# A change to a kernel

A Trainium2 kernel in raw Bass. Each change is traced through the code before it is run; then its result is given, and at the end why.

## The inputs

From the reference program:

~~~python
kernel_name = 'mk_conv_attn_hybrid_d2_conv_nchw128_r2_0a0b21'
~~~

The reference program's inputs, by name, type and shape:

~~~text
x: float32 [8, 64, 32, 32]
L0_conv_w_off1: float32 [18, 64, 3, 3]
L0_conv_b_off1: float32 [18]
L0_conv_w_dc1: float32 [64, 64, 3, 3]
L0_conv_g1: float32 [64]
L0_conv_beta1: float32 [64]
L0_conv_m1: float32 [64]
L0_conv_v1: float32 [64]
L0_conv_w_off2: float32 [18, 64, 3, 3]
L0_conv_b_off2: float32 [18]
L0_conv_w_dc2: float32 [64, 64, 3, 3]
L0_conv_g2: float32 [64]
L0_conv_beta2: float32 [64]
L0_conv_m2: float32 [64]
L0_conv_v2: float32 [64]
L1_attn_Wq: float32 [512, 64]
L1_attn_Wk: float32 [512, 64]
L1_attn_Wv: float32 [512, 64]
L1_attn_Wu: float32 [64, 512]
L1_attn_bu: float32 [64]
L1_ffn_gate_w: float32 [32, 64]
L1_ffn_gate_b: float32 [32]
L1_ffn_weight1: float32 [32, 65, 256]
L1_ffn_weight2: float32 [32, 257, 64]
~~~

## The kernel

This version passes the check below. Parts that the changes do not touch are left out, as marked.

~~~python
import concourse.bass as bass
from concourse import mybir
from contextlib import ExitStack
import numpy as np
F32 = mybir.dt.float32
F16 = mybir.dt.float16
BF16 = mybir.dt.bfloat16
I32 = mybir.dt.int32
U16 = mybir.dt.uint16
ALU = mybir.AluOpType
ACT = mybir.ActivationFunctionType
AX = mybir.AxisListType
NIMG, C, H, W = 8, 64, 32, 32
PAIRS = NIMG // 2
P = 128
PIX = H * W
TAPS = 9
NOFF = 2 * TAPS
PADR, PADC = 1, 1
HP, WP = H + 2 * PADR, W + 2 * PADC
BANK = 512
EPS_BN = 1e-5
REACH = 2
HALVES, HALF_ROWS = 2, H // 2
HALF_PIX = HALF_ROWS * W
TILE_ROWS, TILE_COLS = 4, 8
TR, TC = H // TILE_ROWS, W // TILE_COLS
WIN_ROWS, WIN_COLS = TILE_ROWS + 2 * REACH, TILE_COLS + 2 * REACH
GUARD = 4
# ... lines 30 to 33 left out
UNIT_ROWS = TILE_ROWS
PLACES = UNIT_ROWS * W
UNITS = [(row, ky) for row in range(H // UNIT_ROWS) for ky in range(3)]
PITCH = W + WIN_COLS - TILE_COLS + REACH + 2
# ... lines 38 to 40 left out
def group_rows(g, axis):
    return slice(32 * (2 * g + axis), 32 * (2 * g + axis) + ROWS_OFF)
def half_of(pair, g):
    return g ^ (pair // 2)
def source_half(cv, pair, g):
    half = g if cv.k else half_of(pair, g)
    return slice(C * half, C * half + C)
# ... lines 48 to 50 left out
class Unit:
    def __init__(self, u, strips_before):
# ... lines 53 to 61 left out
        self.before = strips_before
        for k, strip in enumerate(self.strips):
# ... lines 64 to 112 left out
def offset_at(row, tap, r):
    half, row = divmod(UNIT_ROWS * row, HALF_ROWS)
    return (TAPS * half + tap) * HALF_PIX + (row + r) * W
def columns_pe(nc, m, cv, bank, u, part):
    row, ky = UNITS[u]
    places = UNIT_ROWS * WIN_COLS
    for c in (2 * part, 2 * part + 1):
        for g in range(2):
            rows = group_rows(g, 1)
            at = offset_at(row, 3 * ky, 0) + TILE_COLS * c
            last = nc.tensor.matmul(
                ap(m.ps[:, bank + g, c % 2 * places:], [[2 * places, 3], [WIN_COLS, UNIT_ROWS], [1, WIN_COLS]]),
                m.sel[rows, c, :], ap(m.off_flat[rows, at:], [[HALF_PIX - 2, 3], [W, UNIT_ROWS], [1, WIN_COLS]]),
                start=True, stop=True, skip_group_check=True)
    last.then_inc(cv.filled, 1)
def rows_pe(nc, m, cv, bank, u, strips):
    row, ky = UNITS[u]
    for strip in strips:
        for g in range(2):
            rows = group_rows(g, 0)
            at = offset_at(row, 3 * ky, strip.first)
            last = nc.tensor.matmul(
                ap(m.ps[:, bank + g, 3 * W * (strip.at % UNIT_ROWS):], [[W, 3], [3 * W, strip.n], [1, W]]),
                m.sel[rows, strip.tile_row, :], ap(m.off_flat[rows, at:], [[HALF_PIX, 3], [W, strip.n], [1, W]]),
                start=True, stop=True, skip_group_check=True)
    last.then_inc(cv.filled, 1)
def final_pe(nc, m, cv, bank, row, k):
    for tap in range(TAPS):
        for p in (k, k + 2):
            for g in range(2):
                half = half_of(p, g)
                rows = slice(C * half, C * half + C)
                last = nc.tensor.matmul(m.ps[C * g:C * g + C, bank + p // 2, 0:PLACES], cv.w_dc[rows, tap, :],
                                        m.sampled[rows, row % 2, p, tap, :], start=(tap == 0),
                                        stop=(tap == TAPS - 1 and cv.k == 0), skip_group_check=True)
    if cv.k:
        for p in (k, k + 2):
            for g in range(2):
                rows = source_half(m.convs[0], p, g)
                last = nc.tensor.matmul(
                    m.ps[C * g:C * g + C, bank + p // 2, 0:PLACES].rearrange("p (r c) -> p r c", c=W),
                    m.identity[rows, rows], image_rows(m.convs[0].src, p, row)[rows, :, :], start=False, stop=True,
                    skip_group_check=True)
    last.then_inc(cv.filled, 1)
def image_rows(src, pair, row):
    return src[:, pair, :].rearrange("p (r c) -> p r c", c=WP)[
        :, PADR + UNIT_ROWS * row:PADR + UNIT_ROWS * (row + 1), PADC:PADC + W]
def stage_pool(nc, m, tile_row):
    for pr in range(PAIRS):
        last = nc.gpsimd.tensor_copy(m.stage[:, tile_row % 2, :, pr, :].rearrange("p a (r c) -> p a r c", c=TILE_COLS),
                                     image_rows(m.convs[1].src, pr, tile_row).rearrange("p r (a c) -> p a r c", c=TILE_COLS))
# ... lines 164 to 166 left out
        last = nc.tensor.transpose(m.ps[:, bank, c * P:(c + 1) * P],
                                   m.stage[:, tile_row % 2, c, :, :].rearrange("p i n -> p (i n)"), m.identity[:, :])
    return last
def sampler_pe(nc, pe, m, cv):
    def item_pe(n):
# ... lines 172 to 176 left out
        bank = ring_banks(n)
        if item[0] == "x":
            if item[1:] == (3 * HALF_ROWS // UNIT_ROWS, 0):
# ... lines 180 to 192 left out
    def sample(unit, strip, c):
# ... lines 194 to 197 left out
        for j in range(PAIRS):
            for g in range(2):
                half = half_of(j, g)
                out = m.ps[C * half:C * half + C, j, strip.first * PITCH + TILE_COLS * c + 4:]
                places = strip.n * WIN_COLS
                last = nc.tensor.matmul(
# ... lines 204 to 206 left out
                    start=(strip is unit.strips[0] and c == 0), stop=True, skip_group_check=True)
# ... lines 208 to 212 left out
    pe.wait_ge(cv.off_ready, 8)
    if cv.k:
        pe.wait_ge(m.turned, TR)
    for unit in cv.plan.units:
# ... lines 217 to 221 left out
        for k, (strip, c) in enumerate(groups):
# ... lines 223 to 230 left out
def take(copy, m, cv, unit, j):
    return copy(ap(m.sampled[:, unit.row % 2, j, 3 * unit.ky, :], [[TAPS * PLACES, 2], [W, 3 * UNIT_ROWS], [1, W]]),
                ap(m.ps[:, j, 4:], [[BANK, 2], [PITCH, 3 * UNIT_ROWS], [1, W]]))
# ... lines 234 to 243 left out
    hy = ap(m.hy[:, unit.u % 2, g, strip.at * HAT_ROW:], [[TILE_COLS, 3 * TC], [HAT_ROW, strip.n], [1, WIN_COLS]])
# ... lines 245 to 250 left out
def sampler_act(nc, act, m, cv):
    def item_act(n):
        item = cv.plan.items[n]
        bank = ring_banks(n)
# ... lines 255 to 267 left out
        if item[0] == "x":
            n = X_HATS // 6
            nc.scalar.activation(ap(m.hx[:, u % 2, 0, n * item[2]:], [[X_HATS, 2], [2 * n, 3], [1, n]]),
                                 ap(m.ps[:, bank, :], [[BANK, 2], [n, 3], [1, n]]), ACT.Abs).then_inc(cv.emptied, 1)
        else:
            strips = cv.plan.units[u].y_items[item[2]]
            n_rows = sum(strip.n for strip in strips)
            nc.scalar.activation(ap(m.hy[:, u % 2, 0, strips[0].at * HAT_ROW:], [[Y_HATS, 2], [HAT_PITCH, 3 * n_rows], [1, W]]),
                                 ap(m.ps[:, bank, :], [[BANK, 2], [W, 3 * n_rows], [1, W]]), ACT.Abs
# ... lines 277 to 328 left out
def weighted_all(nc, pe, m, cv, count, tile_row, part, ky):
    if count >= RING:
        pe.wait_ge(cv.all_emptied, count - RING + 2)
    for col in (2 * part, 2 * part + 1):
        for j in range(4):
            for g in range(2):
                image = IMAGES[g][j]
                rows = source_half(cv, j, g)
                last = nc.tensor.matmul(
                    m.ps[32 * j:32 * j + 32, FIRST_BANK + (count + g) % RING, (col % 2) * 192:(col % 2) * 192 + 192],
                    m.tiled[rows, tile_row, image // 2, col, :], cv.w_dc[rows, 3 * ky:3 * ky + 3, :], start=True, stop=True, skip_group_check=True)
                if col % 2 and j == 3:
                    last.then_inc(cv.all_filled, 1)
def distances_all(nc, pe, m, cv, count, h, tap, axis, version):
    if count >= RING:
        pe.wait_ge(cv.all_emptied, count - RING + 2)
    for g in range(2):
        rows = group_rows(g, axis)
        nc.tensor.matmul(m.ps[:, FIRST_BANK + (count + g) % RING, :], m.sel[rows, version, :],
                         m.off[rows, h, tap, :], start=True, stop=True,
                         skip_group_check=True).then_inc(cv.all_filled, 1)
def all_pe(nc, pe, m, cv):
    count, n = 0, 0
    pe.wait_ge(cv.moved[1], MOVES)
    pe.wait_ge(cv.off_ready, 8)
# ... lines 354 to 356 left out
    for h in range(HALVES):
        for bank in range(PAIRS):
            if h:
                pe.wait_ge(cv.finished, 2 * bank + 2)
            nc.tensor.matmul(m.ps[:, bank, :], m.zeros[:, 0:P], m.zeros[:, :], start=True, stop=True,
                             skip_group_check=True)
        for tap in range(TAPS):
# ... lines 364 to 369 left out
            for col in range(TC):
                distances_all(nc, pe, m, cv, count, h, tap, 1, col)
                count += 2
                for tile_row in range(TR):
# ... lines 374 to 377 left out
                    for j in range(4):
                        for g in range(2):
                            image = IMAGES[g][j]
                            last = nc.tensor.matmul(
                                m.ps[C * (image % 2):C * (image % 2) + C, image // 2, :],
                                m.y[32 * j:32 * j + 32, g, tile_row, col, kx * C:(kx + 1) * C],
                                m.s_all[32 * j:32 * j + 32, n % ALL_SLOTS, g, :],
                                start=False, stop=True, skip_group_check=True)
                    last.then_inc(cv.sampled, 1)
        for pr in range(PAIRS if cv.k else 0):
            for g in range(2):
                rows = source_half(m.convs[0], pr, g)
                src = m.convs[0].src[rows, pr, :].rearrange("p (r c) -> p r c", c=WP)
                last = nc.tensor.matmul(m.ps[C * g:C * g + C, pr, :].rearrange("p (r c) -> p r c", c=W),
                                        m.identity[rows, rows],
                                        src[:, PADR + HALF_ROWS * h:PADR + HALF_ROWS * (h + 1), PADC:PADC + W],
                                        start=False, stop=True, skip_group_check=True)
        if cv.k:
            last.then_inc(cv.summed, 1)
    for tile_row in range(0 if cv.k else TR):
        if tile_row == 0:
            pe.wait_ge(cv.all_emptied, count)
        if tile_row >= 2:
            pe.wait_ge(m.turned, tile_row - 1)
        pe.wait_ge(m.staged, PAIRS * (tile_row + 1))
        turn_pe(nc, m, ring_banks(tile_row), tile_row).then_inc(cv.summed, 1)
def all_pool(nc, pool, m, cv):
    if cv.k:
        pool.wait_ge(m.turned, TR)
# ... lines 407 to 413 stand in the diff
                                  image_rows(cv.src, pr, tile_row).rearrange("p r (a c) -> p a r c", c=TILE_COLS)
                                  ).then_inc(cv.tiled, 1)
    if cv.k == 0:
        pool.wait_ge(cv.finished, FINALS)
        for tile_row in range(TR):
            if tile_row >= 2:
                pool.wait_ge(cv.summed, tile_row - 1)
            stage_pool(nc, m, tile_row)
def all_act(nc, act, m, cv):
    count, n = 0, 0
    for h in range(HALVES):
        for tap in range(TAPS):
            if tap % 3 == 0:
                if n:
                    act.wait_ge(cv.sampled, n)
                for tile_row in range(TR):
                    for part in range(2):
                        for g in range(2):
                            act.wait_ge(cv.all_filled, count + 1)
                            dst = m.y[:, g, tile_row, 2 * part:2 * part + 2, :]
                            nc.scalar.copy(dst.rearrange("p a n -> p (a n)"), ring_bank(m, count)[:, 0:384]
                                           ).then_inc(cv.all_emptied, 1)
                            count += 1
            for col in range(TC):
                if n:
                    act.wait_ge(cv.s_ready[0], 2 * n)
# ... lines 440 to 456 left out
        for pr in range(PAIRS):
# ... lines 458 to 461 left out
def all_dve(nc, dve, m, cv):
    count, n, made = 0, 0, 0
    for h in range(HALVES):
        for tap in range(TAPS):
            if tap % 3 == 0:
                count += 4 * TR
            for col in range(TC):
                for g in range(2):
                    count += 1
                    dve.wait_ge(cv.all_emptied, count)
                    hat = m.hx_all[:, g, :]
                    nc.vector.tensor_scalar(hat, hat, 1.0, 1.0, ALU.min, ALU.subtract).then_inc(cv.hats, 1)
                    made += 1
                for tile_row in range(TR):
                    n += 1
                    if n > ALL_SLOTS:
                        dve.wait_ge(cv.sampled, n - ALL_SLOTS)
                    for g in range(2):
                        count += 1
                        dve.wait_ge(cv.all_emptied, count)
                        hat = m.hy_all[:, g, :]
                        nc.vector.tensor_scalar(hat, hat, 1.0, 1.0, ALU.min, ALU.subtract).then_inc(cv.hats, 1)
                        made += 1
                        dve.wait_ge(cv.hats, made)
                        nc.vector.tensor_tensor(m.s_all[:, n % ALL_SLOTS, g, :], hat, m.hx_all[:, g, :], ALU.mult
                                                ).then_inc(cv.s_ready[0], 1)
# ... lines 488 to 500 stand in the diff
                for g in range(2):
# ... lines 502 to 530 stand in the diff
        nc.vector.tensor_copy(m.parts[:, bank, 1, :], o).then_inc(cv.split, 1)
# ... lines 532 to 537 stand in the diff
            sp.wait_ge(cv.split, 3 * (2 * half + g + 1))
            for j in range(4):
                sp.dma_start(cv.scratch[half, g, :, j, :, :].rearrange("k t n -> t k n"),
                             m.parts[32 * j:32 * j + NOFF, 2 * half + g, :, :]).then_inc(cv.bounced[half][g], 16)
        for g in range(2):
            sp.wait_ge(cv.bounced[half][g], 64)
            for axis in range(2):
                r = 32 * (2 * g + axis)
                sp.dma_start(m.off[r:r + ROW_COORD, half, :, :],
                             cv.scratch[half, g, :, :, TAPS * axis:TAPS * (axis + 1), :].rearrange("k j t n -> (k j) t n")
                             ).then_inc(cv.moved[half], 16)
MOVES = 4 * 16
CONV1_LOADS = 16 * 10
HEADS, WINDOW, TQ = 8, 32, 32
HG = 2
H4 = HEADS // HG
KEYS = TQ + WINDOW
TILES = P // TQ
BLOCKS = PIX // P
EPS_LN = 1e-5
STATS = 2 * PIX // P
MASK_SCALE, MASKED = 32768.0, -65504.0
class Attention:
    pass
class Experts:
    pass
class LayerNorm:
    pass
def norm_pe(nc, pe, m, ln, beside):
    for pr in range(PAIRS):
# ... lines 568 to 572 left out
        for b in range(PIX // P):
            last = nc.tensor.transpose(m.ps[:, 4 * (pr % 2) + b // 4, b % 4 * P:(b % 4 + 1) * P],
                                       m.tokens[:, pr, b * P:(b + 1) * P], m.identity[:, :])
        last.then_inc(ln.turned, 1)
    for pr in range(PAIRS):
# ... lines 578 to 586 left out
def norm_act(nc, act, m, ln, beside):
# ... lines 588 to 594 left out
    for stage in range(PAIRS + 1):
        if stage in beside:
            beside[stage]()
        pr = stage
        if pr < PAIRS:
            act.wait_ge(ln.squares_summed, pr + 1)
            nc.scalar.activation(ln.rstd[:, pr, :], ln.squares[:, pr, :], ACT.Sqrt, bias=m.eps_ln[:, 0:1],
# ... lines 602 to 604 left out
        pr = stage - 1
# ... lines 606 to 609 left out
def norm_dve(nc, dve, m, ln):
    def over_channels(stat):
        return stat.rearrange("p (b a) -> p b a", a=2).unsqueeze(3).to_broadcast([P, PIX // P, 2, C])
    def centre(pr):
# ... lines 614 to 616 left out
        nc.vector.tensor_reduce(ln.mean[:, pr, :].rearrange("p (b a) -> p b a", a=2), turned, AX.X, ALU.add
# ... lines 618 to 624 left out
    def variance(pr):
        dve.wait_ge(ln.squared, pr + 1)
        nc.vector.tensor_reduce(ln.squares[:, pr, :].rearrange("p (b a) -> p b a", a=2),
                                ln.square[:, pr % 2, :, :].rearrange("p b (a c) -> p b a c", a=2), AX.X, ALU.add
# ... lines 629 to 633 left out
    for pr in range(PAIRS):
# ... lines 635 to 641 left out
    for pr in range(PAIRS):
# ... lines 643 to 650 left out
SPAN = WINDOW + P
# ... lines 652 to 654 left out
def attention_pe(nc, pe, m, at):
    def queries(i, b, carry=None):
# ... lines 657 to 659 left out
        for h in range(H4):
            for image in range(2):
                rows = slice(C * image, C * image + C)
                if carry is not None and (h, image) == (H4 - 1, 1):
                    carry()
                last = nc.tensor.matmul(m.ps[:, image, h * P:(h + 1) * P], at.a_heads[rows, h, :],
                                        at.window[rows, b % 4, WINDOW:SPAN], start=True, stop=True)
                if h == H4 - 1:
                    last.then_inc(at.g_in_psum, 1)
    def scores(i, b, carry=None):
# ... lines 670 to 673 left out
        for hg in range(HG):
            rows = slice(TQ * hg, TQ * hg + TQ)
            nc.tensor.matmul(m.ps[:, 2 + hg, :], m.spread_q[rows, :], m.mask[rows, :], start=True, stop=False,
                             skip_group_check=True)
        for image in range(2):
            for j in range(TILES):
                first = (image * TILES + j % 2 * 2 + j // 2) * KEYS
                for hg in range(HG):
                    rows = slice(C * hg, C * hg + C)
# ... lines 683 to 685 left out
                    last = nc.tensor.matmul(m.ps[:, 2 + hg, first:first + KEYS], at.g[rows, b % 2, image, j, :],
                                            keys[rows, b % 4, j * TQ:j * TQ + KEYS], start=False, stop=True,
                                            skip_group_check=True)
# ... lines 689 to 715 left out
    def values(b, image):
        for odd in range(2):
            first = (image * 2 + odd) * P
            for hg in range(HG):
                k = odd * HG + hg
                for late in range(2):
                    rows = slice(KEYS * late, KEYS * late + KEYS)
                    last = nc.tensor.matmul(m.ps[C * hg:C * hg + C, 5 + late, first:first + P],
                                            at.xw[rows, b % 2, odd, C * image:C * image + C],
                                            at.pt[rows, image, k * P:(k + 1) * P], start=True, stop=True,
                                            skip_group_check=True)
        last.then_inc(at.z_in_psum, 1)
    def project_values(i, b):
# ... lines 729 to 733 left out
        for h in range(H4):
            for image in range(2):
                last = nc.tensor.matmul(m.ps[C * image:C * image + C, 7, 0:P],
                                        at.b_heads[:, h, :], z[:, image, h, :, :], start=(h == 0), stop=(h == H4 - 1),
                                        skip_group_check=True)
# ... lines 739 to 819 left out
def attention_dve(nc, dve, m, at):
    bank = m.ps[:, 2:4, :].rearrange("p a (g k) -> p a g k", k=KEYS)
    def block(b):
        return at.p[:, b % SLOTS_P, :, :, :, :].rearrange("p h a o (l k) -> p h (a o l) k", k=KEYS)
    def less_max(i, b):
        st = at.stats[:, b % SLOTS_P, :, :, :]
        dve.wait_ge(at.scores_in_psum, i * BODY + b + 1)
        nc.vector.tensor_reduce(st[:, 0, :, :], bank, AX.X, ALU.max).then_inc(at.max_ready, 1)
        dve.wait_ge(at.max_ready, i * BODY + b + 1)
        nc.vector.tensor_tensor(block(b), bank, st[:, 0, :, :].unsqueeze(3).to_broadcast([P, 2, TILES * HG, KEYS]),
                                ALU.subtract).then_inc(at.shifted, 1)
    def sums(i, b):
        st = at.stats[:, b % SLOTS_P, :, :, :]
        dve.wait_ge(at.exp_ready, i * BODY + b + 1)
        nc.vector.tensor_reduce(st[:, 1, :, :], block(b), AX.X, ALU.add).then_inc(at.sum_ready, 1)
# ... lines 835 to 842 left out
    def join(i, b):
        dve.wait_ge(at.projected, i * BODY + b + 2)
        halves = m.tokens[:, :, :].rearrange("p a (h n) -> p (a h) n", n=BODY * P)
# ... lines 846 to 873 left out
def attention_pool(nc, pool, m, at):
    def windows(b):
# ... lines 876 to 879 left out
        cols = slice(b % BLOCKS * P, b % BLOCKS * P + SPAN)
        nc.gpsimd.tensor_copy(at.window[:, b % 4, :], at.xh[:, b // BLOCKS, cols]).then_inc(at.windows_ready, 1)
        for image in range(2):
            there, here = slice(C * (1 - image), C * (1 - image) + C), slice(C * image, C * image + C)
# ... lines 884 to 887 left out
            nc.gpsimd.tensor_copy(at.swapped[there, b % 4, :], at.xh[here, b // BLOCKS, cols]
# ... lines 889 to 902 left out
EXPERTS, TOPK, HID = 32, 8, 256
LEFT_OUT = -3.0e38
GROUPS = NIMG * EXPERTS // P
PER_GROUP = NIMG // GROUPS
# ... lines 907 to 912 left out
def experts_pe(nc, pe, m, ex):
    def logits(group):
        pe.wait_ge(ex.ln.normed, 2 * group + 2)
        pe.wait_ge(ex.ln.centred, 3 + group)
        for half in range(2):
            for pr in (2 * group, 2 * group + 1):
                last = nc.tensor.matmul(m.ps[2 * EXPERTS * (pr % 2):2 * EXPERTS * (pr % 2 + 1), 4 * group + half, :],
                                        m.w_gate[:, :], ex.ln.xh[pr][:, half * BANK:(half + 1) * BANK],
# ... lines 921 to 933 left out
    for g in range(GROUPS):
        for c in range(CHUNKS):
            for k in range(PER_GROUP):
                b = PER_GROUP * g + k
                last = nc.tensor.matmul(m.ps[EXPERTS * k:EXPERTS * (k + 1), POOLED, g * C:(g + 1) * C],
                                        ex.pt[:, c, b * EXPERTS:(b + 1) * EXPERTS],
                                        ex.xt[:, c, b // 2, (b % 2) * C:(b % 2 + 1) * C],
                                        start=(c == 0), stop=(c == CHUNKS - 1), skip_group_check=True)
# ... lines 942 to 944 left out
        last = nc.tensor.transpose(m.ps[0:C, POOLED_TURNED, g * P:(g + 1) * P], ex.pooled_rows[:, g * C:(g + 1) * C],
                                   m.identity[:, :])
# ... lines 947 to 949 left out
    for e in range(EXPERTS):
        q, k = divmod(e, SIDE)
        last = nc.tensor.matmul(m.ps[ROWS * k:ROWS * (k + 1), HIDDEN_BANKS[q // 2], q % 2 * HID:(q % 2 + 1) * HID],
                                ex.pooled[0:C + 1, e, :], ex.w1[0:C + 1, e, :], start=True, stop=True,
                                skip_group_check=True)
# ... lines 955 to 962 left out
    for e in range(EXPERTS):
# ... lines 964 to 966 left out
        for part in range(MH):
            last = nc.tensor.matmul(m.ps[ROWS * k:ROWS * (k + 1), ANSWER, q * C:(q + 1) * C],
                                    ex.hidden[:, q // 2, q % 2 * MH + part, k, :], ex.w2[part][:, e, :],
                                    start=(part == 0), stop=(part == MH - 1), skip_group_check=True)
# ... lines 971 to 973 left out
        last = nc.tensor.transpose(m.ps[0:C, ANSWER_TURNED[q // 4], q % 4 * P:(q % 4 + 1) * P],
                                   ex.answer_rows[:, q * C:(q + 1) * C], m.identity[:, :])
# ... lines 976 to 978 left out
        last = nc.tensor.transpose(m.ps[:, ANSWERS, g * C:(g + 1) * C], ex.answer[0:C, g * P:(g + 1) * P],
                                   m.identity[0:C, 0:C])
    last.then_inc(ex.answers_in_psum, 1)
    pe.wait_ge(ex.answer_sb, 1)
    for pr in range(PAIRS):
        if pr >= 2:
            pe.wait_ge(ex.joined, 2 * (pr - 1))
        for half in range(2):
            for image in range(2):
                b = 2 * pr + image
                rows = slice(EXPERTS * (b % PER_GROUP), EXPERTS * (b % PER_GROUP + 1))
                last = nc.tensor.matmul(m.ps[C * image:C * image + C, 4 + 2 * (pr % 2) + half, :],
                                        ex.answers[rows, b // PER_GROUP, :],
                                        ex.pick[rows, b // PER_GROUP, half * BANK:(half + 1) * BANK],
                                        start=True, stop=True, skip_group_check=True)
            last.then_inc(ex.spread, 1)
def experts_act(nc, act, m, ex):
    def logits(g):
        act.wait_ge(ex.logits_in_psum, g + 1)
        for half in range(2):
            nc.scalar.activation(ex.pick[:, g, half * BANK:(half + 1) * BANK], m.ps[:, 4 * g + half, :],
                                 ACT.Identity, bias=m.b_gate[:, 0:1]).then_inc(ex.logits_ready, 1)
    def exponentials(g):
        act.wait_ge(ex.gate_max, g + 1)
        act.wait_ge(ex.left_out, g + 1)
        nc.scalar.activation(ex.pick[:, g, :], ex.pick[:, g, :], ACT.Exp, bias=ex.neg_max[:, g:g + 1],
                             accum_out=ex.gate_sum[:, g:g + 1]).then_inc(ex.gate_exp, 1)
        nc.scalar.activation(ex.rest[:, g, :], ex.rest[:, g, :], ACT.Exp, bias=ex.neg_max[:, g:g + 1]
# ... lines 1007 to 1023 left out
def experts_dve(nc, dve, m, ex):
# ... lines 1025 to 1068 left out
    for pr in range(PAIRS):
        for half in range(2):
            cols = slice(half * BANK, (half + 1) * BANK)
            dve.wait_ge(ex.spread, 2 * pr + half + 1)
            nc.vector.tensor_tensor(m.tokens[:, pr, cols], m.tokens[:, pr, cols],
                                    m.ps[:, 4 + 2 * (pr % 2) + half, :], ALU.add).then_inc(ex.joined, 1)
class Memory:
    pass
def program(nc, a, out):
    ctx = ExitStack()
    with ctx:
        def sb(name, shape, dt=F32):
            return ctx.enter_context(nc.sbuf_tensor(name, shape, dt))
        def sem(name):
            return ctx.enter_context(nc.semaphore(name))
        m = Memory()
        m.ps = ctx.enter_context(nc.psum_tensor("banks", [P, 8, BANK], F32))
        m.sel = sb("sel", [P, TR, P], F16)
        m.identity = sb("identity", [P, P])
        m.xt = sb("xt", [P, TR, TC, P])
        m.tiled = m.xt[:, :, :, :].rearrange("p t c n -> p t (c n)").rearrange("p t (i c n) -> p t i c n", i=PAIRS, c=TC)
        m.zeros = sb("zeros", [P, BANK], F16)
        hy_buffer = sb("hy", [P, 2 * 2 * (PIX + 2 * GUARD)])
        m.hy = hy_buffer[:, 0:4 * Y_HATS].rearrange("p (s g n) -> p s g n", s=2, g=2)
        m.hy_all = hy_buffer[:, 0:2 * BANK].rearrange("p (g n) -> p g n", g=2)
        hx_buffer = sb("hx", [P, 4 * X_HATS])
        m.hx = hx_buffer[:, :].rearrange("p (s g n) -> p s g n", s=2, g=2)
        m.hx_all = hx_buffer[:, 0:2 * BANK].rearrange("p (g n) -> p g n", g=2)
        y_buffer = sb("y", [P, 15360])
        m.y = y_buffer[:, 0:2 * TR * TC * 192].rearrange("p (g t c n) -> p g t c n", g=2, t=TR, c=TC)
        m.sampled = y_buffer[:, 0:2 * PAIRS * TAPS * PLACES].rearrange("p (s j t n) -> p s j t n", s=2, j=PAIRS, t=TAPS)
        m.s = y_buffer[:, 2 * PAIRS * TAPS * PLACES:2 * PAIRS * TAPS * PLACES + SLOTS * 2 * X_HATS].rearrange(
            "p (s g n) -> p s g n", s=SLOTS, g=2)
        s_buffer = sb("s", [P, 3840])
        m.stage = s_buffer[:, 2 * ALL_SLOTS * BANK:2 * ALL_SLOTS * BANK + 2 * PAIRS * P].rearrange(
            "p (s c i n) -> p s c i n", s=2, i=PAIRS, c=TC)
        m.s_all = s_buffer[:, 0:ALL_SLOTS * 2 * BANK].rearrange("p (s g n) -> p s g n", s=ALL_SLOTS, g=2)
        m.tokens = sb("tokens", [P, PAIRS, PIX])
        bn = sb("bn", [P, 2, 4])
        bn_inv = sb("bn_inv", [P, 2])
        inv_row = sb("inv_row", [P, 2, C])
# ... lines 1110 to 1120 stand in the diff
        prepared = sem("prepared")
        bn_sqrt = sem("bn_sqrt")
        bn_steps = sem("bn_steps")
        bn_ready = sem("bn_ready")
        convs, places = [], []
        off_buffer = sb("off", [P, TAPS * PIX], BF16)
# ... lines 1127 to 1133 stand in the diff
            cv.k = k
            spare = 0
# ... lines 1136 to 1142 stand in the diff
            cv.max_turned = sem(f"c{k}_max_turned")
            cv.max_steps = sem(f"c{k}_max_steps")
            cv.flag_ready = sem(f"c{k}_flag_ready")
            cv.off_ready = sem(f"c{k}_off_ready")
            cv.split = sem(f"c{k}_split")
            cv.bounced = [[sem(f"c{k}_bounced{h}{g}") for g in range(2)] for h in range(HALVES)]
            cv.moved = [sem(f"c{k}_moved{h}") for h in range(HALVES)]
            cv.scratch = nc.dram_tensor(f"offsets{k}_dram", (HALVES, 2, 3, 4, NOFF, BANK), BF16, kind="Internal").ap()
            cv.plan = PLANS[k]
            cv.taken = [sem(f"c{k}_taken{i}") for i in range(2)]
            cv.tiled = sem(f"c{k}_tiled")
            cv.all_filled = sem(f"c{k}_all_filled")
            cv.all_emptied = sem(f"c{k}_all_emptied")
            cv.summed = sem(f"c{k}_summed")
            cv.filled = sem(f"c{k}_filled")
            cv.emptied = sem(f"c{k}_emptied")
            cv.hats = sem(f"c{k}_hats")
            cv.s_ready = [sem(f"c{k}_s_ready{g}") for g in range(2)]
            cv.sampled = sem(f"c{k}_sampled")
            cv.finished = sem(f"c{k}_finished")
            convs.append(cv)
        m.w_scaled = sem("w_scaled")
        m.xt_loaded = sem("xt_loaded")
        m.staged, m.turned = sem("staged"), sem("turned")
        source_rows = places[1][:, 0:PAIRS * HP * WP].rearrange("p (i r c) -> p i r c", i=PAIRS, c=WP)
        def finish0(row, k, bank):
            return nc.scalar.activation(
                source_rows[:, k::2, PADR + UNIT_ROWS * row:PADR + UNIT_ROWS * (row + 1), PADC:PADC + W],
                m.ps[:, bank:bank + 2, 0:PLACES].rearrange("p a (r c) -> p a r c", c=W), ACT.Relu,
                bias=bn_shift[:, 0:1], scale=bn_inv[:, 0:1])
        def finish1(row, k, bank):
            return nc.scalar.activation(m.tokens[:, k::2, PLACES * row:PLACES * (row + 1)],
                                        m.ps[:, bank:bank + 2, 0:PLACES], ACT.Relu, bias=bn_shift[:, 1:2])
        def finish0_all(h, pr):
            return nc.scalar.activation(
                source_rows[:, pr, PADR + HALF_ROWS * h:PADR + HALF_ROWS * (h + 1), PADC:PADC + W],
                m.ps[:, pr, :].rearrange("p (r c) -> p r c", c=W), ACT.Relu, bias=bn_shift[:, 0:1],
                scale=bn_inv[:, 0:1])
        def finish1_all(h, pr):
            return nc.scalar.activation(m.tokens[:, pr, BANK * h:BANK * (h + 1)], m.ps[:, pr, :], ACT.Relu,
                                        bias=bn_shift[:, 1:2])
        convs[0].finish, convs[0].finish_all = finish0, finish0_all
        convs[1].finish, convs[1].finish_all = finish1, finish1_all
        at = Attention()
        hx_all = y_buffer[:, 9216:15360]
        hat_all = hy_buffer[:, 0:3072]
# ... lines 1189 to 1201 left out
        at.stats = sb("stats", [P, SLOTS_P, 3, 2, TILES * HG])
        at.mark = sb("mark", [P, 3])
# ... lines 1204 to 1211 left out
        norm_stats = sb("norm_stats", [P, 3, PAIRS, STATS])
# ... lines 1213 to 1215 left out
        for name, ln in (("at", at.ln), ("ex", ex.ln)):
            if ln is at.ln:
                ln.tokens_ready = convs[1].finished
# ... lines 1219 to 1249 left out
        at.max_ready = sem("at_max_ready")
# ... lines 1251 to 1253 left out
        m.spread_q = sb("spread_q", [P, P], F16)
        m.mask = sb("mask", [P, BANK], F16)
        m.eps_ln = sb("eps_ln", [P, 1])
        m.bu = sb("bu", [P, 1])
        m.w_gate = sb("w_gate", [P, 2 * EXPERTS])
        m.b_gate = sb("b_gate", [P, 1])
# ... lines 1260 to 1273 left out
        ex.top = sb("top", [P, GROUPS, TOPK])
        ex.neg_max = sb("neg_max", [P, GROUPS])
        ex.gate_sum = sb("gate_sum", [P, GROUPS])
        ex.gate_rsum = sb("gate_rsum", [P, GROUPS])
# ... lines 1278 to 1294 left out
        ex.gate_exp = sem("ex_gate_exp")
        ex.top_ready = sem("ex_top_ready")
        ex.left_out = sem("ex_left_out")
        ex.answer_whole = sem("ex_answer_whole")
        ex.rsum_ready = sem("ex_rsum_ready")
        ex.pooled_set = sem("ex_pooled_set")
        ex.pooled_copied = sem("ex_pooled_copied")
        ex.pooled_turned = sem("ex_pooled_turned")
        ex.hidden_copied = [sem(f"ex_hidden_copied{i}") for i in range(2)]
        ex.hidden_turned = sem("ex_hidden_turned")
        ex.answer_copied = sem("ex_answer_copied")
        ex.answers_in_psum = sem("ex_answers_in_psum")
        heads_loaded = sem("heads_loaded")
        heads_in_psum, heads_ready, cleared = sem("heads_in_psum"), sem("heads_ready"), sem("cleared")
        out_done = sem("out_done")
        block = ctx.enter_context(nc.Block())
        conv1_loads = [(convs[0].w_dc[:, :, :], a["w_dc1"]), (inv_row[:, :, :], a["inv_row"])]
        for rg in range(4):
            conv1_loads.append((m.sel[32 * rg:32 * rg + ROWS_OFF, :, :], a["sel"][rg]))
            conv1_loads.append((off_buffer.bitcast(U16)[32 * rg + ROW_COORD:32 * rg + ROW_ONE + 1, :], a["places"][rg]))
        loads = [(m.identity[:, :], a["identity"]),
                 (convs[1].w_off[:, :, :], a["w_off2"]), (convs[1].w_dc[:, :, :], a["w_dc2"]),
                 (m.spread_q[:, :], a["spread_q"]), (m.mask[:, :], a["mask"]), (m.bu[:, :], a["bu"]),
                 (m.w_gate[:, :], a["w_gate"]), (m.b_gate[:, :], a["b_gate"])]
        NLOAD = 16 * len(loads)
        @block.sync
        def _(sp):
# ... lines 1322 to 1331 stand in the diff
            for dst, src in loads:
                sp.dma_start(dst, src).then_inc(loaded, 16)
            for cv in convs:
                offsets_sp(nc, sp, m, cv)
            sp.wait_ge(convs[1].finished, FINALS)
            sp.dma_start(w_attn, a["w_attn"]).then_inc(heads_loaded, 16)
            sp.wait_ge(heads_in_psum, 2)
            sp.dma_start(ex.w1[0:C + 1, :, :], a["w1"]).then_inc(ex.w_loaded, 16)
            for k in range(MH):
                sp.dma_start(ex.w2[k], a["w2"][:, k, :, :]).then_inc(ex.w_loaded, 16)
            sp.dma_start(ex.w2_bias, a["w2_bias"]).then_inc(ex.w_loaded, 16)
            for i in range(PAIRS):
                sp.wait_ge(ex.joined, 2 * i + 2)
                sp.dma_start(out[i], m.tokens[:, i, :]).then_inc(out_done, 16)
            sp.wait_ge(out_done, 16 * PAIRS)
        @block.gpsimd
        def _(pool):
            nc.gpsimd.memset(eps_bn[:, :], EPS_BN).then_inc(prepared, 1)
            nc.gpsimd.memset(m.zeros[:, :], 0.0).then_inc(prepared, 1)
            nc.gpsimd.memset(m.eps_ln[:, :], EPS_LN).then_inc(prepared, 1)
            nc.gpsimd.memset(hy_buffer[:, :], 0.0).then_inc(prepared, 1)
            nc.gpsimd.memset(places[1][:, :], 0.0).then_inc(prepared, 1)
            for cv in convs:
                pool.wait_ge(cv.flag_ready, 1)
                flag = nc.gpsimd.value_load(far_flag[0:1, cv.k:cv.k + 1], min_val=0, max_val=1)
                with pool.If(flag == 0):
                    sampler_pool(nc, pool, m, cv)
                with pool.Else():
                    all_pool(nc, pool, m, cv)
            pool.wait_ge(convs[1].finished, FINALS)
# ... lines 1362 to 1372 left out
        def _(act):
            act.wait_ge(w_off_loaded, 48)
            act.wait_ge(prepared, 1)
            for k in range(2):
                nc.scalar.activation(bn_tmp[:, k:k + 1], bn[:, k, 3:4], ACT.Sqrt, bias=eps_bn[:, 0:1]
                                     ).then_inc(bn_sqrt, 1)
            act.wait_ge(m.conv1_loaded, CONV1_LOADS)
            nc.scalar.activation(inv_row[:, 1, :], inv_row[:, 1, :], ACT.Sqrt, bias=eps_bn[:, 0:1]
# ... lines 1381 to 1383 left out
            for cv in convs:
                offsets_act(nc, act, m, cv)
                act.wait_ge(cv.flag_ready, 1)
                flag = nc.scalar.value_load(far_flag[0:1, cv.k:cv.k + 1], min_val=0, max_val=1)
# ... lines 1388 to 1396 left out
                nc.scalar.copy(at.b_heads[:, :, :], m.ps[:, 7, 0:H4 * C].rearrange("p (h n) -> p h n", h=H4)
                               ).then_inc(heads_ready, 1)
            norm_act(nc, act, m, at.ln, {0: head_products})
            attention_act(nc, act, m, at)
            experts_act(nc, act, m, ex)
        @block.vector
        def _(dve):
            dve.wait_ge(bn_sqrt, 2)
            nc.vector.reciprocal(bn_tmp[:, 2:4], bn_tmp[:, 0:2]).then_inc(bn_steps, 1)
            dve.wait_ge(bn_steps, 1)
            nc.vector.tensor_tensor(bn_inv[:, :], bn[:, :, 0], bn_tmp[:, 2:4], ALU.mult).then_inc(bn_steps, 1)
            dve.wait_ge(bn_steps, 2)
            nc.vector.tensor_tensor(bn_tmp[:, 0:2], bn[:, :, 2], bn_inv[:, :], ALU.mult).then_inc(bn_steps, 1)
            dve.wait_ge(bn_steps, 3)
            nc.vector.tensor_tensor(bn_shift[:, :], bn[:, :, 1], bn_tmp[:, 0:2], ALU.subtract
                                    ).then_inc(bn_ready, 2)
            for cv in convs:
                if cv.k:
                    dve.wait_ge(bn_sqrt, 3)
                    nc.vector.reciprocal(inv_row[:, 1, :], inv_row[:, 1, :]).then_inc(bn_steps, 1)
                    dve.wait_ge(bn_steps, 4)
                    nc.vector.tensor_tensor(inv_row[:, 0, :], inv_row[:, 0, :], inv_row[:, 1, :], ALU.mult
                                            ).then_inc(bn_steps, 1)
                    dve.wait_ge(bn_steps, 5)
                    dve.wait_ge(loaded, NLOAD)
                    nc.vector.tensor_tensor(cv.w_dc[:, :, :], cv.w_dc[:, :, :],
# ... lines 1423 to 1434 stand in the diff
                    sampler_dve(nc, dve, m, cv)
                with dve.Else():
                    all_dve(nc, dve, m, cv)
            dve.wait_ge(convs[1].finished, FINALS)
            norm_dve(nc, dve, m, at.ln)
            attention_dve(nc, dve, m, at)
            dve.wait_ge(at.added, 2 + ALL_BLOCKS)
            nc.vector.tensor_copy(at.mark[:, 0:1], m.bu[:, 0:1]).then_inc(ex.ln.tokens_ready, PAIRS)
            experts_dve(nc, dve, m, ex)
        @block.tensor
        def _(pe):
            pe.wait_ge(prepared, 2)
            for bank in range(8):
                nc.tensor.matmul(m.ps[:, bank, :], m.zeros[:, 0:P], m.zeros[:, :], start=True, stop=True,
                                 skip_group_check=True)
            pe.wait_ge(w_off_loaded, 48)
            for cv in convs:
                offsets_pe(nc, pe, m, cv)
                if cv.k == 0:
                    pe.wait_ge(loaded, NLOAD)
                    pe.wait_ge(m.xt_loaded, 16)
                pe.wait_ge(cv.max_ready, 5)
                nc.tensor.transpose(m.ps[0:1, 0, 0:P], m.abs_max[:, 4:5], m.identity[:, :]).then_inc(cv.max_turned, 1)
                pe.wait_ge(cv.moved[0], MOVES)
                pe.wait_ge(cv.flag_ready, 1)
                flag = nc.tensor.value_load(far_flag[0:1, cv.k:cv.k + 1], min_val=0, max_val=1)
# ... lines 1461 to 1478 left out
            pe.wait_ge(convs[1].finished, FINALS - 1)
# ... lines 1480 to 1483 left out
def constants():
    f32, f16 = np.float32, np.float16
    c = {}
    sel = np.zeros((4, ROWS_OFF, TR, P), f16)
    pixel = np.arange(P) % 32
    for axis in range(2):
        at = [pixel // TILE_COLS, pixel % TILE_COLS][axis]
        for version in range([TR, TC][axis]):
            for row in range(ROW_COORD):
                sel[axis::2, row, version] = np.arange(P) // 32 == row % 4
            sel[axis::2, ROW_COORD, version] = 1
            sel[axis::2, ROW_ONE, version] = -2 - [TILE_ROWS, TILE_COLS][axis] * version - at
    c["sel"] = sel
    places = np.ones((4, 2, TAPS, H, W), f32)
    tap = np.arange(TAPS)[:, None, None]
    places[0::2, 0] = np.arange(H)[:, None] + 2 * (tap // 3)
    places[1::2, 0] = np.arange(W)[None, :] + 2 * (tap % 3)
    places = places.reshape(4, 2, TAPS, HALVES, HALF_PIX).swapaxes(2, 3).copy()
    c["places"] = (places.reshape(4, 2, TAPS * PIX).view(np.uint32) >> 16).astype(np.uint16)
    c["identity"] = np.eye(P, dtype=f32)
    c["spread_q"] = np.tile(np.eye(TQ) * MASK_SCALE, (P // TQ, P // TQ)).astype(f16)
    qq, kk = (np.arange(P) % TQ)[:, None], np.arange(KEYS)[None, :]
    c["mask"] = np.tile(np.where((kk > qq) & (kk <= qq + WINDOW), 0.0, MASKED), (1, TILES * HG)).astype(f16)
    return c
def layout(v):
    d = {}
    x = np.pad(v["x"], ((0, 0), (0, 0), (PADR, PADR), (PADC, PADC)))
    x = x.reshape(PAIRS, 2, C, HP * WP)
    x = np.stack([x[p, [half_of(p, 0), half_of(p, 1)]] for p in range(PAIRS)])
    d["x"] = x.reshape(PAIRS, P, HP * WP).transpose(1, 0, 2)
    tiles = v["x"].reshape(PAIRS, 2, C, TR, TILE_ROWS, TC, TILE_COLS)
    d["xt"] = tiles.transpose(0, 4, 6, 3, 5, 1, 2).reshape(P, TR, TC, P)
# ... lines 1516 to 1521 stand in the diff
    d["b_off"] = np.zeros((P, 2), v["L0_conv_b_off1"].dtype)
    for k in (1, 2):
        for q in range(4):
            d["b_off"][32 * q:32 * q + NOFF, k - 1] = v[f"L0_conv_b_off{k}"].reshape(TAPS, 2).T.reshape(NOFF)
    d["bn"] = np.stack([np.stack([np.tile(v[f"L0_conv_{n}{k}"], 2) for n in ("g", "beta", "m", "v")], 1)
                        for k in (1, 2)], 1)
    per_head = [v[f"L1_attn_W{n}"].reshape(HEADS, C, C).transpose(1, 0, 2) for n in "qkv"]
    per_head.append(v["L1_attn_Wu"].T.reshape(HEADS, C, C).transpose(1, 0, 2))
    d["w_attn"] = np.stack(per_head, 1).reshape(C, 4, HEADS * C)
    d["bu"] = np.tile(v["L1_attn_bu"], 2)[:, None]
    gate = v["L1_ffn_gate_w"].T
    blocks = np.zeros((2, C, 2, EXPERTS), gate.dtype)
    blocks[0, :, 0] = gate
    blocks[1, :, 1] = gate
    d["w_gate"] = blocks.reshape(P, 2 * EXPERTS)
    d["b_gate"] = np.tile(v["L1_ffn_gate_b"], PER_GROUP)[:, None]
    d["w1"] = v["L1_ffn_weight1"].transpose(1, 0, 2)
    w2 = v["L1_ffn_weight2"]
    d["w2"] = w2[:, :HID].reshape(EXPERTS, MH, P, C).transpose(2, 1, 0, 3)
    d["w2_bias"] = np.tile(w2[:, HID], (PER_GROUP, 1))
    return d
def kernel(**inputs):
    import numpy as _np
    import concourse.bacc as _bacc
    from concourse import mybir as _mybir
    from concourse.bass_utils import run_bass_kernel_spmd as _run
# ... lines 1548 to 1558 left out
~~~

## The check

Each version is built for the chip and then run in the instruction-level simulator with its race detector on. The run must end, and the outputs must be finite and agree with the reference within bounds. A version can fail by a data race, a semaphore race, a deadlock, NaN or inf, wrong values, a read of memory that it has not written, or a refusal by the build. The simulator fills memory that was never written with NaN and refuses most reads of bytes that still belong to an earlier tile. The race detector takes semaphore waits and drains, with what follows from them, as order. Queue order serves between TensorE's matmuls and transposes, except in the row-tile case below; on another engine it does not order a compute instruction's write after an earlier compute instruction's read, whatever the distance. It also counts as data races, when nothing orders them, two engines on one PSUM bank and 32-partition quadrant, reads included; two matmuls from different row tiles of one tiling mode into one bank and quadrant; and two Pool instructions in which different Q7 cores both read or both write the same 16 partitions, the cores being counted from each operand's start partition. A wait on an engine's compute instruction covers its earlier compute instructions. Most reads of SBUF or PSUM bytes last written under another tensor's name are refused, padding included.

## Change 1, to the kernel above

~~~diff
--- before.py
+++ after.py
@@ -407,7 +407,8 @@
     else:
         pool.wait_ge(m.xt_loaded, 16)
         for pr in range(PAIRS):
-            pool.wait_ge(m.x_loaded[pr], 16)
+            for half in range(HALVES):
+                pool.wait_ge(m.x_loaded[half][pr], 16)
     for tile_row in range(TR):
         for pr in range(PAIRS):
             nc.gpsimd.tensor_copy(m.tiled[:, tile_row, pr, :, :].rearrange("p a (r c) -> p a r c", c=TILE_COLS),
@@ -488,13 +489,10 @@
 def offsets_pe(nc, pe, m, cv):
     if cv.k:
         pe.wait_ge(m.convs[0].finished, FINALS)
-        for bank in range(4):
-            nc.tensor.matmul(m.ps[:, bank, :], m.zeros[:, 0:P], m.zeros[:, :], start=True, stop=True,
-                             skip_group_check=True)
-    if cv.k == 0:
-        for pr in range(PAIRS):
-            pe.wait_ge(m.x_loaded[pr], 16)
     for half in range(HALVES):
+        if cv.k == 0:
+            for pr in range(PAIRS):
+                pe.wait_ge(m.x_loaded[half][pr], 16)
         for t in range(TAPS):
             r0 = PADR - 1 + t // 3 + half * HALF_ROWS
             for j in range(4):
@@ -502,29 +500,29 @@
                     image = IMAGES[g][j]
                     rows = source_half(cv, image // 2, image % 2)
                     src = cv.src[rows, image // 2, :].rearrange("p (r c) -> p r c", c=WP)
-                    last = nc.tensor.matmul(m.ps[32 * j:32 * j + NOFF, 2 * half + g, :], cv.w_off[rows, t, :],
+                    last = nc.tensor.matmul(m.ps[32 * j:32 * j + 32, 2 * half + g, :], cv.w_off[rows, t, :],
                                             src[:, r0:r0 + HALF_ROWS, t % 3:t % 3 + W],
                                             start=(t == 0), stop=(t == TAPS - 1), skip_group_check=True)
         last.then_inc(cv.off_in_psum, 1)
     if cv.k == 0:
         pe.wait_ge(m.conv1_loaded, CONV1_LOADS)
 def offsets_act(nc, act, m, cv):
-    for bank in range(4):
-        act.wait_ge(cv.off_in_psum, bank // 2 + 1)
-        nc.scalar.activation(m.off32[:, bank, :], m.ps[:, bank, :], ACT.Identity,
-                             bias=m.b_off[:, cv.k:cv.k + 1]).then_inc(cv.off_ready, 1)
-        nc.scalar.activation(m.parts[:, bank, 0, :], m.ps[:, bank, :], ACT.Identity,
-                             bias=m.b_off[:, cv.k:cv.k + 1]).then_inc(cv.off_ready, 1)
+    for half in range(HALVES):
+        act.wait_ge(cv.off_in_psum, half + 1)
+        for bank in (2 * half, 2 * half + 1):
+            nc.scalar.activation(m.off32[bank], m.ps[:, bank, :], ACT.Identity,
+                                 bias=m.b_off[:, cv.k:cv.k + 1]).then_inc(cv.off_ready, 1)
+        for bank in (2 * half, 2 * half + 1):
+            nc.scalar.activation(m.parts[:, bank, 0, :], m.ps[:, bank, :], ACT.Identity,
+                                 bias=m.b_off[:, cv.k:cv.k + 1]).then_inc(cv.off_ready, 1)
 def offsets_dve(nc, dve, m, cv):
-    for bank in range(4):
-        o = m.off32[:, bank, :]
-        dve.wait_ge(cv.off_ready, 2 * bank + 1)
-        nc.vector.tensor_reduce(m.abs_max[:, bank:bank + 1], o, AX.X, ALU.max, apply_absolute_value=True
-                                ).then_inc(cv.max_ready, 1)
-        if bank == 3:
-            dve.wait_ge(cv.max_ready, 4)
-            nc.vector.tensor_reduce(m.abs_max[:, 4:5], m.abs_max[:, 0:4], AX.X, ALU.max).then_inc(cv.max_ready, 1)
-        dve.wait_ge(cv.off_ready, 2 * bank + 2)
+    def largest(bank):
+        dve.wait_ge(cv.off_ready, 4 * (bank // 2) + bank % 2 + 1)
+        nc.vector.tensor_reduce(m.abs_max[:, bank:bank + 1], m.off32[bank], AX.X, ALU.max,
+                                apply_absolute_value=True).then_inc(cv.max_ready, 1)
+    def parts(bank):
+        o = m.off32[bank]
+        dve.wait_ge(cv.off_ready, 4 * (bank // 2) + bank % 2 + 3)
         dve.wait_ge(cv.max_ready, bank + 1)
         nc.vector.tensor_tensor(o, o, m.parts[:, bank, 0, :], ALU.subtract).then_inc(cv.split, 1)
         dve.wait_ge(cv.split, 3 * bank + 1)
@@ -532,6 +530,20 @@
         dve.wait_ge(cv.split, 3 * bank + 2)
         nc.vector.tensor_tensor(m.parts[:, bank, 2, :], o, m.parts[:, bank, 1, :], ALU.subtract
                                 ).then_inc(cv.split, 1)
+    for bank in (0, 1):
+        largest(bank)
+        parts(bank)
+    for bank in (2, 3):
+        largest(bank)
+    dve.wait_ge(cv.max_ready, 4)
+    nc.vector.tensor_reduce(m.abs_max[:, 4:5], m.abs_max[:, 0:4], AX.X, ALU.max).then_inc(cv.max_ready, 1)
+    dve.wait_ge(cv.max_turned, 1)
+    nc.vector.tensor_reduce(m.far[0:1, cv.k:cv.k + 1], m.ps[0:1, 0, 0:P], AX.X, ALU.max).then_inc(cv.max_steps, 1)
+    dve.wait_ge(cv.max_steps, 1)
+    nc.vector.tensor_scalar(m.far_flag[0:1, cv.k:cv.k + 1], m.far[0:1, cv.k:cv.k + 1], REACH, None, ALU.is_ge
+                            ).then_inc(cv.flag_ready, 1)
+    for bank in (2, 3):
+        parts(bank)
 def offsets_sp(nc, sp, m, cv):
     for half in range(HALVES):
         for g in range(2):
@@ -1110,11 +1122,13 @@
         bn_shift = sb("bn_shift", [P, 2])
         bn_tmp = sb("bn_tmp", [P, 4])
         m.abs_max = sb("abs_max", [P, PAIRS + 1])
-        m.off32 = hy_buffer[:, 0:4 * BANK].rearrange("p (b n) -> p b n", b=4)
+        m.off32 = [hy_buffer[:, bank * BANK:(bank + 1) * BANK] for bank in range(2)]
+        m.off32 += [m.tokens[:, 3, half * BANK:(half + 1) * BANK] for half in range(2)]
         m.parts = m.tokens[:, 0:3, :].rearrange("p a n -> p (a n)").bitcast(BF16).rearrange(
             "p (b k n) -> p b k n", b=4, k=3)
         far = sb("far", [1, 6])
         far_flag = sb("far_flag", [1, 2], I32)
+        m.far, m.far_flag = far, far_flag
         m.b_off = sb("b_off", [P, 2])
         eps_bn = sb("eps_bn", [P, 1])
         loaded = sem("loaded")
@@ -1127,7 +1141,7 @@
         m.off = off_buffer[:, :].rearrange("p (h t n) -> p h t n", h=HALVES, t=TAPS)
         m.off_flat = off_buffer[:, :]
         m.convs = convs
-        m.x_loaded = [sem(f"x_loaded{i}") for i in range(PAIRS)]
+        m.x_loaded = [[sem(f"x_loaded{half}{i}") for i in range(PAIRS)] for half in range(HALVES)]
         m.conv1_loaded, w_off_loaded = sem("conv1_loaded"), sem("w_off_loaded")
         for k in range(2):
             cv = Conv()
@@ -1136,7 +1150,7 @@
             place = sb(f"src{k}", [P, PAIRS * HP * WP + spare])
             places.append(place)
             cv.src = place[:, 0:PAIRS * HP * WP].rearrange("p (i n) -> p i n", i=PAIRS)
-            cv.w_off = sb(f"w_off{k}", [P, TAPS, NOFF])
+            cv.w_off = sb(f"w_off{k}", [P, TAPS, 32])
             cv.w_dc = sb(f"w_dc{k}", [P, TAPS, C])
             cv.off_in_psum = sem(f"c{k}_off_in_psum")
             cv.max_ready = sem(f"c{k}_max_ready")
@@ -1322,10 +1336,9 @@
             sp.dma_start(convs[0].w_off[:, :, :], a["w_off1"]).then_inc(w_off_loaded, 16)
             sp.dma_start(m.b_off[:, :], a["b_off"]).then_inc(w_off_loaded, 16)
             sp.dma_start(bn[:, :, :], a["bn"]).then_inc(w_off_loaded, 16)
-            for i in range(2):
-                sp.dma_start(convs[0].src[:, i, :], a["x"][:, i, :]).then_inc(m.x_loaded[i], 16)
-            for i in range(2, PAIRS):
-                sp.dma_start(convs[0].src[:, i, :], a["x"][:, i, :]).then_inc(m.x_loaded[i], 16)
+            for half, cols in enumerate((slice(0, (HALF_ROWS + 2) * WP), slice((HALF_ROWS + 2) * WP, HP * WP))):
+                for i in range(PAIRS):
+                    sp.dma_start(convs[0].src[:, i, cols], a["x"][:, i, cols]).then_inc(m.x_loaded[half][i], 16)
             sp.dma_start(m.xt[:, :, :, :], a["xt"]).then_inc(m.xt_loaded, 16)
             for dst, src in conv1_loads:
                 sp.dma_start(dst, src).then_inc(m.conv1_loaded, 16)
@@ -1423,12 +1436,6 @@
                                             inv_row[:, 0, :].unsqueeze(1).to_broadcast([P, TAPS, C]), ALU.mult
                                             ).then_inc(m.w_scaled, 1)
                 offsets_dve(nc, dve, m, cv)
-                dve.wait_ge(cv.max_turned, 1)
-                nc.vector.tensor_reduce(far[0:1, cv.k:cv.k + 1], m.ps[0:1, 0, 0:P], AX.X, ALU.max
-                                        ).then_inc(cv.max_steps, 1)
-                dve.wait_ge(cv.max_steps, 1)
-                nc.vector.tensor_scalar(far_flag[0:1, cv.k:cv.k + 1], far[0:1, cv.k:cv.k + 1], REACH, None,
-                                        ALU.is_ge).then_inc(cv.flag_ready, 1)
                 dve.wait_ge(cv.flag_ready, 1)
                 flag = nc.vector.value_load(far_flag[0:1, cv.k:cv.k + 1], min_val=0, max_val=1)
                 with dve.If(flag == 0):
@@ -1516,6 +1523,7 @@
     d["inv_row"] = np.tile(np.stack([v["L0_conv_g2"], v["L0_conv_v2"]])[None], (P, 1, 1))
     for k in (1, 2):
         w = v[f"L0_conv_w_off{k}"].reshape(TAPS, 2, C, TAPS).transpose(2, 3, 1, 0).reshape(C, TAPS, NOFF)
+        w = np.pad(w, ((0, 0), (0, 0), (0, 32 - NOFF)))
         d[f"w_off{k}"] = np.concatenate([w, w])
         w = v[f"L0_conv_w_dc{k}"].transpose(1, 2, 3, 0).reshape(C, TAPS, C)
         d[f"w_dc{k}"] = np.concatenate([w, w])
~~~

### Trace

Step 1. The hunks in order.
- `all_pool`: the wait on `m.x_loaded` becomes two-level, `[half][pr]`.
- `offsets_pe`: conv 1's zeroing matmuls on banks 0 to 3 go. The conv 0 input waits move inside the half loop. The output is 32 partitions per `j` instead of 18.
- `offsets_act`: the order per half is now two `off32` copies, then two `parts` copies.
- `offsets_dve`: split into `largest` and `parts`. The flag computation moves in, ahead of `parts(2)` and `parts(3)`.
- Memory: `off32` becomes a list, banks 0 and 1 in `hy_buffer[:, 0:1024]`, banks 2 and 3 in `m.tokens[:, 3, :]`. `m.far` and `m.far_flag` are new names.
- `m.x_loaded` is 2x4 semaphores. `w_off` is `[P, 9, 32]`. The x loads are split by columns. The old flag code leaves the vector block. `layout` pads `w_off`.

Step 2. Input split. The first DMA carries columns 0 to 611 (18 rows of 34), the second 612 to 1155. In half 0, `r0 = PADR - 1 + t // 3` is 0, 1, 2, and 16 rows from there reach row 17 at most, inside the first part. In half 1, `r0` is 16, 17, 18, so rows 16 to 33 are read; rows 16 and 17 came with the first part, which PE awaited already. Each semaphore receives one DMA of 16, so no two in-flight transfers share a count. `all_pool` waits on all eight before reading whole images. PE's later residual reads follow its own eight waits. Covered.

Step 3. Padded weights. `np.pad` turns `(64, 9, 18)` into `(64, 9, 32)`, and the concatenation gives `(128, 9, 32)`, matching the buffer. The matmul is lhsT `[64, 32]`, moving `[64, 16, 32]`, output 32 partitions by 512 fp32: one bank, start partition 0, 32, 64 or 96. All are legal. Pad columns give zero, and `b_off` is zero at those partitions, so `off32` pads are 0 and cannot raise the absolute maximum.

Step 4. Do the removed zeroing matmuls leave anything unwritten or unordered in conv 1? ACT reads all 128 partitions of banks 0 to 3; four values of `j` times 32 rows write all of them, and `start=(t == 0)` clears exactly the bank and quadrant (the Trainium skill's PSUM page gives the zero region as bank by written quadrants). Within one bank and quadrant `j` and `g` are fixed, so `rows` is one row tile for all nine taps. What about conv 0's 64-row matmuls in the same banks, from the other row tile? `pe.wait_ge(m.convs[0].finished, FINALS)` is still first, and ACT raises it after reading results of those matmuls, so the order is by semaphore.

Step 5. Counts. `off_ready` rises: off32[0]=1, off32[1]=2, parts[0]=3, parts[1]=4, then 5, 6, 7, 8. `largest` awaits `4 * (bank // 2) + bank % 2 + 1`: 1, 2, 5, 6. `parts` awaits 3, 4, 7, 8. Both agree, and only ACT increments. `max_ready`: largest(0)=1, (1)=2, (2)=3, (3)=4, joint reduction 5. `parts(bank)` awaits `bank + 1`, so the in-place subtract follows the reduction that read `o`. `split` runs 1 to 3, 4 to 6, 7 to 9, 10 to 12 in bank order; SP awaits 3, 6, 9, 12. Each matches.

Step 6. Can the earlier flag deadlock? DVE stops at `max_turned` before `parts(2)`. PE supplies it after `max_ready` 5, loads and `off_in_psum`; none needs split 9 or 12. PE next awaits `moved[0]`, which needs split 3 and 6, already posted by `parts(0)` and `parts(1)`. SP serves half 0 completely before awaiting split 9. All loads that PE awaits there are issued before `offsets_sp`. No cycle.

Step 7. Bank 0 around the transpose. PE writes `m.ps[0:1, 0, 0:P]` after `max_ready` 5. ACT's two reads of bank 0 are off_ready 1 and 3, and DVE awaited 3 in `parts(0)` before that point. ACT may still be reading banks 2 and 3 for `parts`, which are other banks. DVE's read of bank 0 follows `max_turned`, and PE continues past `flag_ready`, raised after that read by way of `max_steps`.

Step 8. After the flag, may PE sample into banks 2 and 3 while ACT still reads them? The flag no longer implies off_ready 7 and 8. The near path has `pe.wait_ge(cv.off_ready, 8)` before the unit loop, and `all_pe` has the same wait before its bank matmuls. That closes it in both branches; lines 1461 to 1478 are left out.

Step 9. After the flag, ACT writes `m.hy` or `m.hy_all` in `hy_buffer` while DVE may still run `parts(2)` and `parts(3)`. Those touch only `tokens[:, 3, :]` and `parts`. The `hy_buffer` users, `largest` and `parts` for banks 0 and 1, precede the flag's increment on DVE, and a wait covers earlier instructions. This is where the old location would have raced, and the new one does not.

Step 10. `tokens[:, 3, :]` as scratch. `parts` covers 4x3x512 bf16 = 12288 bytes, exactly `tokens[:, 0:3]`, so there is no overlap. `finish1` writes `tokens[:, k::2, ...]`, image 3 included. It awaits final matmuls, which need hats that DVE makes in `sampler_dve` after `parts(3)`; the DVE reads come first through that chain. In the far path the chain runs through `s_ready`. Conv 1's `off32` writes on ACT follow conv 0's DVE reads through `finished`, PE and `off_in_psum`.

Step 11. SP's half 1 bounce reads `parts[2]`, bytes 6144 to 9215 per partition, while `finish1` row 0 writes image 2 at bytes 8192 to 8703. The far path has `pe.wait_ge(cv.moved[1], MOVES)` at its head. In the near path the guarding wait would lie in the left-out sampler lines. The addresses of `parts` and of this write are unaltered, and order under the detector rests on waits, so a later `split` does not remove one.

Step 12. Names and room. `m.far` and `m.far_flag` are set before the block bodies run. `far_flag` remains for the `value_load` calls, each behind `flag_ready`. `off32` views belong to `hy` and `tokens`, each written by ACT under that name before DVE reads. `w_off` grows by 504 bytes each, 1008 per partition, and the whole total cannot be formed because the values of `X_HATS` and `SLOTS_P` are left out. Four extra semaphores are a small growth against the 256 on the core, of which some are reserved. The order of ACT's writes after the Pool memset of `hy_buffer` rests on left-out lines; those writes now cover fewer bytes of it.

Step 13. Nothing printed fails. The riskiest new access is PE's sampling in banks 2 and 3 after an earlier flag, closed by `pe.wait_ge(cv.off_ready, 8)`. Next is ACT's hat writes beside DVE's late `parts`, closed by the move of `off32[2]` and `off32[3]` to `tokens`. The remaining doubt is left-out code and space. The forecast is a pass.

Verdict before the run: it passes the check (chance of passing: 88 in 100).

### Result

The version passed the check.

## Why change 1 passed

A near version failed with a data race:

~~~text
RaceCondition: Single-core race (core 0)
WRITE(hy) without proper synchronization with prior op READ(hy) which is DVE instruction #20, but this WRITE is only synchronized with DVE instructions through #17.
Prior Instruction I-9015 : DVE TensorTensor wait:S[c0_split]>=8 out=[dt.bfloat16@tokens_set+4096:[[8192, 128], [1, 512]]] in=[dt.float32@hy_set+1024:[[4128, 128], [1, 512]], dt.bfloat16@tokens_set+3584:[[8192, 128], [1, 512]]] op=AluOpType.subtract  update:S[c0_split]++1
[cut]
~~~

From that version to this one:

~~~diff
--- before.py
+++ after.py
@@ -511,5 +511,5 @@
         act.wait_ge(cv.off_in_psum, half + 1)
         for bank in (2 * half, 2 * half + 1):
-            nc.scalar.activation(m.off32[:, bank, :], m.ps[:, bank, :], ACT.Identity,
+            nc.scalar.activation(m.off32[bank], m.ps[:, bank, :], ACT.Identity,
                                  bias=m.b_off[:, cv.k:cv.k + 1]).then_inc(cv.off_ready, 1)
         for bank in (2 * half, 2 * half + 1):
@@ -519,8 +519,8 @@
     def largest(bank):
         dve.wait_ge(cv.off_ready, 4 * (bank // 2) + bank % 2 + 1)
-        nc.vector.tensor_reduce(m.abs_max[:, bank:bank + 1], m.off32[:, bank, :], AX.X, ALU.max,
+        nc.vector.tensor_reduce(m.abs_max[:, bank:bank + 1], m.off32[bank], AX.X, ALU.max,
                                 apply_absolute_value=True).then_inc(cv.max_ready, 1)
     def parts(bank):
-        o = m.off32[:, bank, :]
+        o = m.off32[bank]
         dve.wait_ge(cv.off_ready, 4 * (bank // 2) + bank % 2 + 3)
         dve.wait_ge(cv.max_ready, bank + 1)
@@ -1123,5 +1123,6 @@
         bn_tmp = sb("bn_tmp", [P, 4])
         m.abs_max = sb("abs_max", [P, PAIRS + 1])
-        m.off32 = hy_buffer[:, 0:4 * BANK].rearrange("p (b n) -> p b n", b=4)
+        m.off32 = [hy_buffer[:, bank * BANK:(bank + 1) * BANK] for bank in range(2)]
+        m.off32 += [m.tokens[:, 3, half * BANK:(half + 1) * BANK] for half in range(2)]
         m.parts = m.tokens[:, 0:3, :].rearrange("p a n -> p (a n)").bitcast(BF16).rearrange(
             "p (b k n) -> p b k n", b=4, k=3)
~~~

The easiest break is the moved flag. Once `flag_ready` is raised ahead of `parts(2)` and `parts(3)`, the engines waiting on it can enter the sampler while DVE still uses `off32` for banks 2 and 3. The line that keeps this right is `m.off32 += [m.tokens[:, 3, half * BANK:(half + 1) * BANK] for half in range(2)]`. The late parts then read and write `tokens`, and only banks 0 and 1, finished before the flag, lie in `hy_buffer`.

The near version kept `m.off32 = hy_buffer[:, 0:4 * BANK]`. Its message names a DVE subtract waiting on `c0_split` 8, reading `hy` at 1024 and writing `tokens` at 4096: bank 2, the last operation of `parts(2)`. Counting conv 0's DVE instructions from the four batch-norm ones, the flag's `tensor_scalar` is #17 and this subtract #20. The writer was therefore ordered only through the flag. It is not named; likely it is ACT's hat write into `m.hy`, since `m.hy_all` is `hy_buffer[:, 0:2 * BANK]` and ends at element 1023, before the read at 1024.

In the kernel before the change, the flag stood after all of `offsets_dve`, so a wait on it covered every read of `off32`. The deciding rule, from the check's description and this message, is that a wait on an engine's compute instruction covers its earlier compute instructions, not its later ones.

On a chip. No chip run of this version is shown, and a pass in the simulator leaves that open.

The trace in hindsight. Step 9 decided it: it asked about hat writes beside the late `parts` and closed the question by the new location, adding that the old one would have raced, as the near run shows. Step 13 ranked this access second, behind banks 2 and 3. Step 9 is too wide in naming `m.hy_all`: that view covers only banks 0 and 1 of the old `off32`, and in the far path ACT's first wait on `all_filled` follows PE's `pe.wait_ge(cv.moved[1], MOVES)`, which needs split 12 and so all the late `parts`. The counts of steps 2, 5, 10, 11 and 12 recompute. Steps 8, 11 and 12 name left-out lines, and step 10's chain through `sampler_dve` also rests on them. The pass settles, for the branches the test's inputs took, the doubts about `finish1` beside SP's bounce, about the `hy_buffer` memset and about space. Which branch each conv took is not printed; a branch that neither took is not run.

To carry over. When a flag or semaphore increment is moved ahead of work on the same engine, list the buffers that work still touches and check that no engine released by the flag writes them, reads those that the work writes, or accesses a PSUM bank and quadrant that the work uses, without a later wait.
